# A change to a kernel

A Trainium2 kernel in raw Bass. Each change is traced through the code before it is run; then its result is given, and at the end why.

## The inputs

From the reference program:

~~~python
kernel_name = 'mk_flamingo_gated_d4_seqx_r8_c29ca9'
~~~

The reference program's inputs, by name, type and shape:

~~~text
x: float32 [16, 56, 256]
ctx_512: float32 [16, 1500, 64]
g_xattn: float32 [4]
g_ffn: float32 [4]
L0_xattn_Wq: float32 [256, 256]
L0_xattn_Wkv_expand: float32 [512, 64]
L0_xattn_Wout: float32 [256, 256]
L0_ffn_Wg: float32 [16, 256]
L0_ffn_W1: float32 [16, 176, 256]
L0_ffn_W2: float32 [16, 256, 176]
L0_ffn_W3: float32 [16, 176, 256]
L0_ffn_W1s: float32 [352, 256]
L0_ffn_W2s: float32 [256, 352]
L0_ffn_W3s: float32 [352, 256]
L1_xattn_Wq: float32 [2048, 256]
L1_xattn_w_kc_q: float32 [16, 128, 192]
L1_xattn_w_kc_kv: float32 [16, 128, 64]
L1_xattn_W_qr: float32 [16, 192, 64]
L1_xattn_W_kr: float32 [16, 64, 64]
L1_xattn_Wo: float32 [256, 2048]
L1_ffn_weight: float8_e4m3fn [256, 256]
L1_ffn_weight_scale: float32 []
L1_ffn_input_scale: bfloat16 []
L2_xattn_Wq: float32 [2048, 256]
L2_xattn_w_kc_q: float32 [16, 128, 192]
L2_xattn_w_kc_kv: float32 [16, 128, 64]
L2_xattn_W_qr: float32 [16, 192, 64]
L2_xattn_W_kr: float32 [16, 64, 64]
L2_xattn_Wo: float32 [256, 2048]
L2_ffn_router_w: float32 [256, 8]
L2_ffn_gate_w: float32 [8, 256, 512]
L2_ffn_up_w: float32 [8, 256, 512]
L2_ffn_down_w: float32 [8, 512, 256]
L3_xattn_Wq: float32 [2048, 256]
L3_xattn_w_kc_q: float32 [16, 128, 192]
L3_xattn_w_kc_kv: float32 [16, 128, 64]
L3_xattn_W_qr: float32 [16, 192, 64]
L3_xattn_W_kr: float32 [16, 64, 64]
L3_xattn_Wo: float32 [256, 2048]
L3_ffn_router_w: float32 [16, 256]
L3_ffn_expert_bias: float32 [16]
L3_ffn_gate_proj: float32 [16, 256, 224]
L3_ffn_up_proj: float32 [16, 256, 224]
L3_ffn_down_proj: float32 [16, 224, 256]
~~~

## The kernel

This version passes the check below. Parts that the changes do not touch are left out, as marked.

~~~python
from contextlib import ExitStack
import numpy as np
import concourse.bass as bass
from concourse import mybir
FP32 = mybir.dt.float32
F32R = mybir.dt.float32r
BF16 = mybir.dt.bfloat16
U8 = mybir.dt.uint8
I32 = mybir.dt.int32
ALU = mybir.AluOpType
ACT = mybir.ActivationFunctionType
AX = mybir.AxisListType
B, S, H, L, D = 16, 56, 256, 1500, 64
NH, K, CQ = 16, 128, 192
T = B * S
NT = T // 128
KC = H // 128
HALF = T // 2
NP = NH // 2
KP = 125
NC = L // KP
SB = 500
NS = L // SB
CG = NC // NS
# ... lines 25 to 30 stand in the diff
        self.eng, self.sem, self.n = eng, sem, 0
    def mark(self, ins):
        self.n += 1
        ins.then_inc(self.sem, 1)
    def link(self, ins):
        self.mark(ins)
        self.eng.wait_ge(self.sem, self.n)
# ... lines 38 to 41 left out
        self.used, self.turn = [0, 0], 0
    def start(self):
        self.turn = 1 - self.turn
# ... lines 45 to 50 left out
        for sem in self.sets[1 - self.turn][:self.used[1 - self.turn]]:
            sp.sem_clear(sem)
class Stage:
# ... lines 54 to 61 left out
    def sb(self, name, shape, dt=FP32):
        return self.stack.enter_context(self.nc.sbuf_tensor(f"{self.name}_{name}", shape, dt))
    def sem(self, name):
        if not self.started:
            self.started = True
            self.semaphores.start()
        return self.semaphores.take()
# ... lines 69 to 72 left out
def load_inputs(nc, G):
    with Stage(nc, "load") as st:
        loaded, k0_done, tanh_done = st.sem("loaded"), st.sem("k0_done"), st.sem("tanh_done")
        k0 = st.sb("k0", [128, T])
        with nc.Block() as block:
# ... lines 78 to 90 left out
            def _(dve):
# ... lines 92 to 94 left out
                dve.tensor_tensor(G["k0"][:, 1, :], k0[:, :], G["k0"][:, 0, :].bitcast(FP32),
                                  ALU.subtract).then_inc(k0_done, 1)
class Rotation:
    def __init__(self, G, st):
        self.G = G
        self.cosT, self.sinT = st.sb("cosT", [128, L]), st.sb("sinT", [128, L])
        self.cosN, self.sinN = st.sb("cosN", [KP, NC * D]), st.sb("sinN", [KP, NC * D])
# ... lines 102 to 130 stand in the diff
        sp.dma_start(self.G["kvt_lo"][rows, :], self.lo[:, u, :].bitcast(FP32)).then_inc(self.out_t[u], 16)
    def wait_stored(self, sp):
        for u in range(2):
            sp.wait_ge(self.out_t[u], B // 4 * 32)
            sp.wait_ge(self.out_n[u], B // 4 * 16)
    def sines(self, pool, i, m, u):
        pool.wait_ge(self.in_n[u], i * 16 + 16)
        pool.tensor_tensor(self.cm[:, u], self.cn[:, u], self.sinN[:, :].unsqueeze(1).broadcast_to([KP, 2, NC * D]),
                           ALU.mult).then_inc(self.sin_n, 1)
        pool.wait_ge(self.in_t[u], i * 32 + 32)
        pool.tensor_tensor(self.cs[:, u, :], self.cs[:, u, :], self.sinT[:, :], ALU.mult).then_inc(self.sin_t, 1)
    def cosines(self, dve, i, m, u):
        dve.wait_ge(self.in_t[u], i * 32 + 32)
        dve.tensor_tensor(self.ct[:, u, :], self.ct[:, u, :], self.cosT[:, :], ALU.mult).then_inc(self.cos_t, 1)
# ... lines 145 to 175 stand in the diff
        if l == 0:
            shapes = {"wq": [HD, NH, H], "wk": [HD, NH, D], "wv": [HD, NH, D], "wo": [HD, NH, H]}
        else:
            shapes = {"wqr": [D, NH, CQ], "wkr": [D, NH, D], "wc": [K, NH, CQ] if l == 2 else [CQH, 2, NH, K],
                      "wq": [K, NH, H], "wv": [K, NH, D], "wo": [K, NH, H]}
        self.tiles = {n: st.sb(n, shape) for n, shape in shapes.items()}
        self.sources = {n: G[f"L{l}_{n}"] for n in shapes}
    def __getitem__(self, n):
        return self.tiles[n]
    def load(self, sp, loaded):
        for n, tile in self.tiles.items():
            sp.dma_start(tile[:], self.sources[n]).then_inc(loaded, 16)
    def wait(self, sp, loaded):
        sp.wait_ge(loaded, 16 * len(self.tiles))
def normalise(nc, G, name, W=None):
    x, xT, PS, ident = G["x"], G["xT"], G["PS"], G["ident"]
# ... lines 192 to 240 left out
def fold_small(nc, G, W, A, Bm):
    PS = G["PS"]
    wq, wk, wv, wo = (W[n] for n in ("wq", "wk", "wv", "wo"))
# ... lines 244 to 277 left out
def fold_latent(nc, G, l, W, A, Bm, Q=None, N=None):
    PS = G["PS"]
    rotated = Q is not None
    wq, wqr, wkr, wv, wo, wc = (W[n] for n in ("wq", "wqr", "wkr", "wv", "wo", "wc"))
    with Stage(nc, f"fold{l}") as st:
        M = None if rotated else st.sb("M", [K, NH, D])
        Nn = N if rotated else st.sb("N", [CQH, 2, NH, D])
        n_ready, b_ready, m_ready, a_ready = (st.sem(n) for n in ("n_ready", "b_ready", "m_ready", "a_ready"))
        n_done, b_done, m_done, a_high, a_done = (
            st.sem(n) for n in ("n_done", "b_done", "m_done", "a_high", "a_done"))
        with nc.Block() as block:
# ... lines 289 to 292 left out
            def _(pe):
                for g in range(4):
                    for h in range(4 * g, 4 * g + 4):
                        for c in range(2):
                            o = (c * 4 + h % 4) * D
                            last = pe.matmul(PS[g][0:CQH, o:o + D], wqr[:, h, CQH * c:CQH * c + CQH], wkr[:, h, :],
# ... lines 299 to 307 stand in the diff
                    for h in range(NH):
                        if h < 4:
                            pe.wait_ge(n_done, h + 1)
                        else:
# ... lines 312 to 369 left out
    PS, xT = G["PS"], G["xT"]
# ... lines 371 to 391 left out
def store_groups(sp, G, q_all, groups, lo_done, stored):
    for n in range(1, len(groups), 2):
        p, e = groups[n]
        sp.wait_ge(lo_done, 2 * n + 2)
        b0, c0 = B // 2 * e, 2 * (p - 1) * S
# ... lines 397 to 400 left out
def split_queries(block, PS, q_all, groups, q_ready, hi_done, lo_done):
    def places(n, p, e, odd):
        src = PS[n % 4][64 * odd:64 * odd + 64, 0:HALF].rearrange("p (b s) -> p b s", s=S)
# ... lines 404 to 406 left out
    def _(act):
        for n, (p, e) in enumerate(groups):
            act.wait_ge(q_ready, n + 1)
            for odd in range(2):
                src, hi, _ = places(n, p, e, odd)
# ... lines 412 to 420 left out
    PS, xT = G["PS"], G["xT"]
# ... lines 422 to 509 left out
def attend_short(nc, G, q_all, ctxT):
    PS, ident, k0, v0 = G["PS"], G["ident"], G["k0"], G["v0"]
    SCALE = float(H // NH) ** -0.5
    W0 = 4 * 128
    with Stage(nc, "att0") as st:
        mask = st.sb("mask", [128, NT, S])
        qst = st.sb("qst", [128, 2, NH * S], F32R)
        pw = st.sb("p", [128, 2, (NT - 1) * S + 128])
        pT = st.sb("pT", [S, 2, T])
        mx, rs = st.sb("mx", [128, 2, NT]), st.sb("rs", [128, 2, NT])
# ... lines 520 to 523 left out
        mask_in, s_ready, masked, maxed, centred, exp_done, summed, inverted = (
            st.sem(n) for n in ("mask_in", "s_ready", "masked", "maxed", "centred", "exp_done", "summed", "inverted"))
        q_in = [st.sem(f"q_in{s}") for s in range(2)]
        t_ready, t_copied, o_ready, o_scaled, c_ready, c_copied, placed = (
            st.sem(n) for n in ("t_ready", "t_copied", "o_ready", "o_scaled", "c_ready", "c_copied", "placed"))
        rot = Rotation(G, st)
        def pairs(eng, step):
            def two(i, first):
# ... lines 532 to 534 left out
        with nc.Block() as block:
# ... lines 536 to 555 left out
            def _(pe):
                def scores(m, first):
                    for s in range(2):
                        pe.wait_ge(q_in[s], m * 16 + 16)
                        if not first:
                            pe.wait_ge(masked, 2 * m + s - 1)
                        for t in range(NT):
                            for part in range(2):
                                last = pe.matmul(PS[s][:, t * S:t * S + S], qst[:, s, 128 * t:128 * t + 128],
                                                 k0[:, part, bass.ds((2 * m + s) * S, S)],
                                                 start=part == 0, stop=part == 1)
                        last.then_inc(s_ready, 1)
# ... lines 568 to 603 left out
            def _(dve):
                dve.wait_ge(mask_in, 16)
                dve.wait_ge(rot.tables, 64)
                def step(i, m, u, first, fresh):
# ... lines 608 to 618 left out
                    if not first:
                        rot.lows(dve, m - 1, 1 - u)
                    for s in range(2):
                        n = 2 * m + s + 1
                        dve.wait_ge(exp_done, n)
                        dve.tensor_reduce(rs[:, s, :], p[s], AX.X, ALU.add).then_inc(summed, 1)
                        dve.wait_ge(summed, n)
                        dve.reciprocal(rs[:, s, :], rs[:, s, :]).then_inc(inverted, 1)
                    for s in range(2):
                        n = 2 * m + s + 1
                        dve.wait_ge(inverted, n)
                        dve.wait_ge(o_ready, n)
# ... lines 631 to 637 stand in the diff
            def _(act):
                def step(i, m, u, first, fresh):
                    for s in range(2):
                        act.wait_ge(centred, 2 * m + s + 1)
                        act.activation(p[s], p[s], ACT.Exp, scale=SCALE).then_inc(exp_done, 1)
                    for s in range(2):
                        for g, (a, z) in enumerate(((0, W0), (W0, T))):
                            act.wait_ge(t_ready, 2 * (2 * m + s) + g + 1)
                            act.activation(pT[:, s, a:z], PS[2 + g][0:S, 0:z - a], ACT.Copy).then_inc(t_copied, 1)
                    for s in range(2):
                        if not first:
                            act.wait_ge(placed, 4 * m)
                        act.wait_ge(c_ready, 2 * m + s + 1)
                        for odd in range(2):
                            copy_context(act, PS[6 + s], cT[:, s], odd, c_copied)
                    rot.highs(act, i, m, u, fresh)
                pairs(act, step)
            @block.gpsimd
# ... lines 656 to 661 stand in the diff
                        pool.wait_ge(c_copied, 2 * (2 * m + s) + 2)
                        for odd in range(2):
                            place_context(pool, ctxT, cT[:, s], (2 * m + s) * S, odd, placed)
                            pool.wait_ge(placed, 2 * (2 * m + s) + odd + 1)
                def step(i, m, u, first, fresh):
                    rot.sines(pool, i, m, u)
                    if not first:
                        pool.wait_ge(rot.sin_t, m + 1)
                        place(m - 1)
                pairs(pool, step)
                pool.wait_ge(rot.sin_t, B // 2)
                place(B // 2 - 1)
def copy_context(act, bank, cT, odd, c_copied):
    n = (NT + 1 - odd) // 2
    tiles = cT.rearrange("p h s -> p (h s)").rearrange("p (t r) -> p t r", r=128)
    act.activation(tiles[:, odd:NT:2, :], bank[64 * odd:64 * odd + D, 0:128 * n].rearrange("p (t r) -> p t r", r=128),
                   ACT.Copy).then_inc(c_copied, 1)
# ... lines 679 to 941 stand in the diff
        o_ready, x_done = st.sem("o_ready"), st.sem("x_done")
        with nc.Block() as block:
            @block.sync
            def _(sp):
                Stage.semaphores.clear_earlier(sp)
            @block.tensor
            def _(pe):
                for t in range(NT):
                    for h in range(NP):
                        last = pe.matmul(PS[t][:, 0:H], ctxT[:, h, 128 * t:128 * t + 128], Bm[:, h, :],
                                         start=h == 0, stop=h == NP - 1)
                    last.then_inc(o_ready, 1)
# ... lines 954 to 959 left out
def route(nc, G, l, E, top, kind, rows, groups_per_expert):
    PS, xT, ident = G["PS"], G["xT"], G["ident"]
    with Stage(nc, f"route{l}") as st:
        wr, tie = st.sb("wr", [128, KC, E]), st.sb("tie", [128, E * E])
        bias = st.sb("bias", [128, E])
# ... lines 965 to 968 left out
        in_w, lg_ready, to_exp, exp_done, chain, comb_ready, tr_ready, tr_copied, stored = (
# ... lines 970 to 974 left out
        with nc.Block() as block:
# ... lines 976 to 999 left out
            def _(act):
                act.wait_ge(to_exp, 1)
                act.activation(e[:, :, :], (lg if kind == "sigmoid" else e)[:, :, :], ACT.Exp,
                               scale=-1.0 if kind == "sigmoid" else 1.0).then_inc(exp_done, 1)
# ... lines 1004 to 1054 left out
def experts(nc, G, l, chunks, group_rows, W):
    PS, xT, x, ident = G["PS"], G["xT"], G["x"], G["ident"]
    GU = 2 * KC * 128
    groups = 128 // group_rows
    with Stage(nc, f"moe{l}") as st:
        raw = st.sb("raw", [128, 2, GU + H])
# ... lines 1061 to 1075 left out
        def emit(eng, chunk):
            chunk(0, 0, True, True)
            chunk(0, 1, False, True)
            done = (chunks - 1) // 2
            with eng.Fori(1, done) as i:
                for s in range(2):
                    chunk(i, s, False, True)
            for c in range(2 * done, chunks):
                chunk(done, c % 2, False, c < chunks - 1)
# ... lines 1085 to 1222 left out
def quantised_linear(nc, G, W):
    PS, xT, x = G["PS"], G["xT"], G["x"]
    with Stage(nc, "fp8") as st:
        w8, wi, wm = st.sb("w8", [128, KC, H], U8), st.sb("wi", [128, KC, H], I32), st.sb("wm", [128, KC, H], I32)
        wv, w2, wb = st.sb("wv", [128, KC, H]), st.sb("w2", [128, KC, H]), st.sb("wb", [128, KC, H], BF16)
        s16, sf, ws = st.sb("s16", [128, 1], BF16), st.sb("sf", [128, 1]), st.sb("ws", [128, 1])
        rs, sw = st.sb("rs", [128, 1]), st.sb("sw", [128, 1])
        y, step, q = st.sb("y", [128, KC, T]), st.sb("step", [128, KC, T]), st.sb("q", [128, KC, T], BF16)
        weights_in, in_w, chain, w_ready, q_ready, o_ready, x_done = (
# ... lines 1232 to 1280 left out
        self.all = tensor[:, :]
    def __getitem__(self, i):
        return self.all[:, 512 * i:512 * i + 512]
MOE = {
# ... lines 1285 to 1289 left out
def program(nc, G, out):
    with ExitStack() as stack:
        def sb(name, shape, dt=FP32):
            return stack.enter_context(nc.sbuf_tensor(name, shape, dt))
# ... lines 1294 to 1300 stand in the diff
        G["PS"] = Banks(stack.enter_context(nc.psum_tensor("banks", [128, 8 * 512], FP32)))
        Stage.semaphores = Semaphores(nc, stack)
        for l in range(4):
            attention(nc, G, l)
        feed_forward(nc, G, 3, None)
        with Stage(nc, "store") as st:
            stored = st.sem("stored")
# ... lines 1308 to 1313 left out
def feed_forward(nc, G, l, W):
# ... lines 1315 to 1317 left out
    else:
        E, top, kind, rows, width = MOE[l]
# ... lines 1320 to 1322 left out
def attention(nc, G, l):
    with Stage(nc, f"keep{l}") as keep:
        Bm = keep.sb("B", [128, NP, H])
# ... lines 1326 to 1328 left out
        with Stage(nc, f"mats{l}") as st:
            if l == 2:
                Q, N = st.sb("Q", [128, 2, NH, KC, CQ], F32R), st.sb("N", [CQH, 2, NH, D])
            else:
                A = st.sb("A", [128, KC, NH, D])
            with Stage(nc, f"weights{l}") as weights:
                W = FoldWeights(G, weights, l)
# ... lines 1336 to 1340 left out
                elif l == 2:
                    fold_latent(nc, G, l, W, None, Bm, Q, N)
                else:
                    fold_latent(nc, G, l, W, A, Bm)
            q_all = st.sb("q", [128, B, NH, S], F32R)
            if l == 2:
                rotated_queries(nc, G, Q, N, q_all)
            else:
                queries(nc, G, l, A, q_all)
# ... lines 1350 to 1356 stand in the diff
def rope_tables(length, dim):
    inv = (1.0 / np.float32(10000.0) ** (np.arange(0, dim, 2, dtype=np.float32) / np.float32(dim))).astype(np.float32)
    f = np.arange(length, dtype=np.float32)[:, None] * inv[None, :]
# ... lines 1360 to 1430 left out
    arrays, G = {}, {}
    for name, a in laid_out({k: np.asarray(v) for k, v in inputs.items()}).items():
        arrays[f"{name}_dram"] = a
        G[name] = nc.dram_tensor(f"{name}_dram", a.shape, mybir.dt.from_np(a.dtype), kind="ExternalInput").ap()
# ... lines 1435 to 1438 left out
~~~

## The check

Each version is built for the chip and then run in the instruction-level simulator with its race detector on. The run must end, and the outputs must be finite and agree with the reference within bounds. A version can fail by a data race, a semaphore race, a deadlock, NaN or inf, wrong values, a read of memory that it has not written, or a refusal by the build. The simulator fills memory that was never written with NaN and refuses most reads of bytes that still belong to an earlier tile. The race detector takes semaphore waits and drains, with what follows from them, as order. Queue order serves between TensorE's matmuls and transposes, except in the row-tile case below; on another engine it does not order a compute instruction's write after an earlier compute instruction's read, whatever the distance. It also counts as data races, when nothing orders them, two engines on one PSUM bank and 32-partition quadrant, reads included; two matmuls from different row tiles of one tiling mode into one bank and quadrant; and two Pool instructions in which different Q7 cores both read or both write the same 16 partitions, the cores being counted from each operand's start partition. A wait on an engine's compute instruction covers its earlier compute instructions. Most reads of SBUF or PSUM bytes last written under another tensor's name are refused, padding included.

## Change 1, to the kernel above

~~~diff
--- before.py
+++ after.py
@@ -25,6 +25,11 @@
 CQH = CQ // 2
 EPS = 1e-5
 FP8_MAX = 448.0
+DV = D + 1
+HH = NH // 2
+UNITS = 12
+PIECES = 2 * NT
+Q4 = L // 4
 PARTS = ((0, 0), (0, 1), (1, 0))
 class Count:
     def __init__(self, eng, sem):
@@ -102,29 +107,29 @@
         self.ct, self.cs = st.sb("ct", [128, 2, L]), st.sb("cs", [128, 2, L])
         self.hi, self.lo = st.sb("hi", [128, 2, L], F32R), st.sb("lo", [128, 2, L], F32R)
         self.cn, self.cm = st.sb("cn", [KP, 2, 2, NC * D]), st.sb("cm", [KP, 2, 2, NC * D])
-        self.vs = st.sb("vs", [KP, 2, 2, NC, 2, D], F32R)
+        self.vs = st.sb("vs", [KP, 2, 2, NC, DV])
         self.tables = st.sem("tables")
         self.in_t, self.in_n = ([st.sem(f"{n}{u}") for u in range(2)] for n in ("in_t", "in_n"))
         self.out_t, self.out_n = ([st.sem(f"{n}{u}") for u in range(2)] for n in ("out_t", "out_n"))
-        (self.sin_n, self.sin_t, self.cos_n, self.cos_t, self.sum_t, self.sum_n, self.hi_t, self.hi_n, self.lo_t,
-         self.lo_n) = (st.sem(n) for n in ("sin_n", "sin_t", "cos_n", "cos_t", "sum_t", "sum_n", "hi_t", "hi_n",
-                                           "lo_t", "lo_n"))
+        (self.ones, self.sin_n, self.sin_t, self.cos_n, self.cos_t, self.sum_t, self.sum_n, self.hi_t, self.lo_t) = (
+            st.sem(n) for n in ("ones", "sin_n", "sin_t", "cos_n", "cos_t", "sum_t", "sum_n", "hi_t", "lo_t"))
     def load_tables(self, sp):
         for dst, src in ((self.cosT, "cosT"), (self.sinT, "sinT"), (self.cosN, "cosN"), (self.sinN, "sinN")):
             sp.dma_start(dst[:, :], self.G[src]).then_inc(self.tables, 16)
     def load(self, sp, m, u, fresh):
         if not fresh:
             sp.wait_ge(self.lo_t, m - 1)
-            sp.wait_ge(self.lo_n, m - 1)
+            sp.wait_ge(self.sum_n, 2 * m - 2)
         rows = bass.ds(m * 128, 128)
         sp.dma_start(self.cn[:, u], self.G["ctxN"][bass.ds(m * 2, 2)].rearrange("b p n -> p b n")
                      ).then_inc(self.in_n[u], 16)
         sp.dma_start(self.ct[:, u, :], self.G["ctxT"][rows, :]).then_inc(self.in_t[u], 16)
         sp.dma_start(self.cs[:, u, :], self.G["ctxTs"][rows, :]).then_inc(self.in_t[u], 16)
     def store(self, sp, m, u):
-        sp.wait_ge(self.lo_n, m + 1)
+        sp.wait_ge(self.ones, 1)
+        sp.wait_ge(self.sum_n, 2 * m + 2)
         sp.dma_start(self.G["kvn"][bass.ds(m * 2, 2)].rearrange("b p n -> p b n"),
-                     self.vs[:, u].rearrange("p b c h d -> p b (c h d)").bitcast(FP32)).then_inc(self.out_n[u], 16)
+                     self.vs[:, u].rearrange("p b c d -> p b (c d)")).then_inc(self.out_n[u], 16)
         sp.wait_ge(self.lo_t, m + 1)
         rows = bass.ds(m * 128, 128)
         sp.dma_start(self.G["kvt_hi"][rows, :], self.hi[:, u, :].bitcast(FP32)).then_inc(self.out_t[u], 16)
@@ -145,31 +150,29 @@
         dve.wait_ge(self.sin_n, m + 1)
         dve.tensor_tensor(self.cn[:, u], self.cn[:, u], self.cosN[:, :].unsqueeze(1).broadcast_to([KP, 2, NC * D]),
                           ALU.mult).then_inc(self.cos_n, 1)
-    def sums(self, dve, m, u):
+    def one_columns(self, pool):
+        pool.memset(self.vs[:, :, :, :, D:DV], 1.0).then_inc(self.ones, 1)
+    def sums(self, dve, i, m, u, fresh):
         dve.wait_ge(self.cos_t, m + 1)
         dve.wait_ge(self.sin_t, m + 1)
         dve.tensor_tensor(self.ct[:, u, :], self.ct[:, u, :], self.cs[:, u, :], ALU.add).then_inc(self.sum_t, 1)
         dve.wait_ge(self.cos_n, m + 1)
+        if not fresh:
+            dve.wait_ge(self.out_n[u], i * 16)
         cn, cm = (v[:, u].rearrange("p b (c e d) -> p (b c) e d", e=2, d=D // 2) for v in (self.cn, self.cm))
+        rows = self.vs[:, u].rearrange("p b c d -> p (b c) d")
         for e in range(2):
-            dve.tensor_tensor(cn[:, :, e], cn[:, :, e], cm[:, :, 1 - e], ALU.add).then_inc(self.sum_n, 1)
+            dve.tensor_tensor(rows[:, :, D // 2 * e:D // 2 * e + D // 2], cn[:, :, e], cm[:, :, 1 - e],
+                              ALU.add).then_inc(self.sum_n, 1)
     def highs(self, act, i, m, u, fresh):
         if not fresh:
             act.wait_ge(self.out_t[u], i * 32)
-            act.wait_ge(self.out_n[u], i * 16)
         act.wait_ge(self.sum_t, m + 1)
         act.activation(self.hi[:, u, :], self.ct[:, u, :], ACT.Copy).then_inc(self.hi_t, 1)
-        act.wait_ge(self.sum_n, m * 2 + 2)
-        act.activation(self.vs[:, u].rearrange("p b c h d -> p (b c) h d")[:, :, 0, :],
-                       self.cn[:, u].rearrange("p b (c d) -> p (b c) d", d=D), ACT.Copy).then_inc(self.hi_n, 1)
     def lows(self, dve, m, u):
         dve.wait_ge(self.hi_t, m + 1)
         dve.tensor_tensor(self.lo[:, u, :], self.ct[:, u, :], self.hi[:, u, :].bitcast(FP32),
                           ALU.subtract).then_inc(self.lo_t, 1)
-        dve.wait_ge(self.hi_n, m + 1)
-        parts = self.vs[:, u].rearrange("p b c h d -> p (b c) h d")
-        dve.tensor_tensor(parts[:, :, 1, :], self.cn[:, u].rearrange("p b (c d) -> p (b c) d", d=D),
-                          parts[:, :, 0, :].bitcast(FP32), ALU.subtract).then_inc(self.lo_n, 1)
 class FoldWeights:
     def __init__(self, G, st, l):
         HD = H // NH
@@ -299,9 +302,9 @@
                                              start=True, stop=True)
                     last.then_inc(n_ready, 1)
                 for g in range(4):
-                    for h in range(4 * g, 4 * g + 4):
-                        o = h % 4 // 2 * H
-                        last = pe.matmul(PS[4 + g][h % 2 * 64:h % 2 * 64 + 64, o:o + H], wv[:, h, :], wo[:, h, :],
+                    for h in (2 * g, 2 * g + HH, 2 * g + 1, 2 * g + 1 + HH):
+                        o, r = h % 2 * H, h // HH * 64
+                        last = pe.matmul(PS[4 + g][r:r + 64, o:o + H], wv[:, h, :], wo[:, h, :],
                                          start=True, stop=True)
                     last.then_inc(b_ready, 1)
                 if rotated:
@@ -631,7 +634,7 @@
                         dve.tensor_tensor(oc[:, s, 0:NT, :], PS[4 + s][:, 0:NT * D].rearrange("p (t d) -> p t d", t=NT),
                                           rs[:, s, :].unsqueeze(2).broadcast_to([128, NT, D]),
                                           ALU.mult).then_inc(o_scaled, 1)
-                    rot.sums(dve, m, u)
+                    rot.sums(dve, i, m, u, fresh)
                 pairs(dve, step)
                 rot.lows(dve, B // 2 - 1, 1)
             @block.scalar
@@ -656,6 +659,7 @@
             def _(pool):
                 pool.memset(oc[:, :, NT, :], 0.0).then_inc(pad_done, 1)
                 pool.memset(pw[:, :, NT * S:], 0.0).then_inc(pad_done, 1)
+                rot.one_columns(pool)
                 pool.wait_ge(rot.tables, 64)
                 def place(m):
                     for s in range(2):
@@ -679,263 +683,227 @@
 def place_context(pool, ctxT, cT, at, odd, placed):
     pool.tensor_copy(ctxT[64 * odd:64 * odd + 64, :, bass.ds(at, S)],
                      cT.rearrange("p (h two) s -> p two h s", two=2)[:, odd]).then_inc(placed, 1)
-def attend_long(nc, G, l, q_all, ctxT):
-    PS, ident = G["PS"], G["ident"]
-    PST, PSO = PS[6], PS[7]
-    GROUPS = ((0, 2), (2, 4), (4, 7))
-    SLOT = (0, 1, 2, 3, 0, 1, 2, 3, 4, 0, 1, 2, 3, 4)
-    HC = NC // 2
-    SUMS = {2: (0, 0), 3: (0, HC), 4: (1, 0), 5: (1, HC), 0: (2, 0), 1: (2, HC)}
-    N = B * NT
+def attend_long(nc, G, l, ctxT):
+    PS = G["PS"]
     with Stage(nc, f"att{l}") as st:
-        qst = st.sb("qst", [128, 2, NH * S], F32R)
-        kst = st.sb("kst", [128, 2, 2, L], F32R)
-        vst = st.sb("vst", [KP, 2, NC, 2 * D], F32R)
-        p = st.sb("p", [128, 2, L])
-        raw = st.sb("raw", [KP, NS, CG, 128])
-        pT = st.sb("pT", [KP, 2, 5, NC, 128], F32R)
-        nm = st.sb("nm", [128, 2])
-        sums, rs = st.sb("sums", [128, 2, NT]), st.sb("rs", [128, NT])
-        low = st.sb("low", [D, 384])
-        cu, rsb = st.sb("cu", [D, 2, T]), st.sb("rsb", [D, 2, T])
-        qk_in, v_in = ([st.sem(f"{n}{s}") for s in range(2)] for n in ("qk_in", "v_in"))
-        s_ready, max_ready, exp_done, t_ready, raw_ready, mid_ready, act_high, dve_high, pool_low, dve_low = (
-            st.sem(n) for n in ("s_ready", "max_ready", "exp_done", "t_ready", "raw_ready", "mid_ready", "act_high",
-                                "dve_high", "pool_low", "dve_low"))
-        o_ready, half_copied, o_added, inverted, spread, spread_copied, placed = (
-            st.sem(n) for n in ("o_ready", "half_copied", "o_added", "inverted", "spread", "spread_copied", "placed"))
-        def emit(eng, steps):
-            steps(0, True, False)
-            with eng.Fori(1, B // 2 - 1) as i:
-                steps(i, False, False)
-            steps(B // 2 - 1, False, True)
+        kh, kl = st.sb("kh", [128, 4, L], F32R), st.sb("kl", [D + 2, 4, L], F32R)
+        v = st.sb("v", [KP, 4, NC, DV])
+        q, qm = st.sb("q", [128, 4, NH * S], F32R), st.sb("qm", [D + 2, 4, NH * S], F32R)
+        p = st.sb("p", [KP, 3, 2, HALF])
+        top = st.sb("top", [128, 2, NT, 2])
+        nm = st.sb("nm", [128, 2, NT])
+        nmh, nml = st.sb("nmh", [NT, 2, 128], F32R), st.sb("nml", [NT, 2, 128], F32R)
+        rr = st.sb("rr", [D + 1, 4, HALF])
+        cu, rsb = st.sb("cu", [128, 2, HALF]), st.sb("rsb", [128, 2, HALF])
+        qk_in, v_in, m_in = ([st.sem(f"{n}{s}") for s in range(4)] for n in ("qk_in", "v_in", "m_in"))
+        ones, st_ready, exp_done, pv_done, mx_ready, mx_done, nm_ready, nt_ready, high_done, low_done = (
+            st.sem(n) for n in ("ones", "st_ready", "exp_done", "pv_done", "mx_ready", "mx_done", "nm_ready", "nt_ready",
+                                "high_done", "low_done"))
+        cu_done, rr_done, placed = (st.sem(n) for n in ("cu_done", "rr_done", "placed"))
+        rs_out, rs_in = ([st.sem(f"{n}{e}") for e in range(2)] for n in ("rs_out", "rs_in"))
+        def emit(eng, batch):
+            for s in range(4):
+                batch(0, s, s, False)
+            with eng.Fori(1, B // 4 - 1) as i:
+                for s in range(4):
+                    batch(i, s, i * 4 + s, False)
+            for s in range(4):
+                batch(B // 4 - 1, s, B - 4 + s, s == 3)
+        def landed(s, b):
+            return (b - s % 4) * 8 + 32
+        def known(n, least):
+            return isinstance(n, int) and n < least
         with nc.Block() as block:
             @block.sync
             def _(sp):
                 Stage.semaphores.clear_earlier(sp)
-                def load(i, s):
-                    b = 2 * i + s
-                    sp.dma_start(qst[:, s, :].bitcast(FP32),
-                                 q_all[bass.ds(b, 1)].rearrange("b p n -> (b p) n")).then_inc(qk_in[s], 16)
+                sp.wait_ge(ones, 1)
+                def load(s, b):
                     for half in range(2):
-                        for part, src in enumerate(("kvt_hi", "kvt_lo")):
-                            sp.dma_start(kst[64 * half:64 * half + 64, s, part, :].bitcast(FP32),
-                                         G[src][bass.ds(b * D, D), :]).then_inc(qk_in[s], 16)
-                    sp.dma_start(vst[:, s].rearrange("p c d -> p (c d)").bitcast(FP32),
+                        sp.dma_start(kh[64 * half:64 * half + 64, s, :].bitcast(FP32),
+                                     G["kvt_hi"][bass.ds(b * D, D), :]).then_inc(qk_in[s], 16)
+                    rows = G["q"][bass.ds(b, 1)].rearrange("b p n -> (b p) n")
+                    sp.dma_start(q[:, s, :].bitcast(FP32), rows).then_inc(qk_in[s], 16)
+                    sp.dma_start(qm[0:D, s, :].bitcast(FP32), rows[0:D, :]).then_inc(qk_in[s], 16)
+                    sp.dma_start(kl[0:D, s, :].bitcast(FP32),
+                                 G["kvt_lo"][bass.ds(b * D, D), :]).then_inc(qk_in[s], 16)
+                    sp.dma_start(v[:, s].rearrange("p c d -> p (c d)"),
                                  G["kvn"][bass.ds(b, 1)].rearrange("b p n -> (b p) n")).then_inc(v_in[s], 16)
+                def shifts(s, b):
+                    sp.wait_ge(low_done, b + 1)
+                    for r, part in enumerate((nmh, nml)):
+                        sp.dma_start(qm[D + r:D + r + 1, s, :].rearrange("o (t p) -> o t p", t=NT).bitcast(FP32),
+                                     part[:, s % 2, :].bitcast(FP32)).then_inc(m_in[s], 16)
+                def scales(e, s, b):
+                    hh = 2 * b + e
+                    sp.wait_ge(rr_done, hh + 1)
+                    if not known(b, 2):
+                        sp.wait_ge(placed, hh - 3)
+                    sp.dma_start(G["rs"][bass.ds(hh, 1), :], rr[D:D + 1, (2 * s + e) % 4, :]).then_inc(rs_out[e], 16)
+                    sp.wait_ge(rs_out[e], b * 16 + 16)
+                    sp.dma_start(rsb[64 * e:64 * e + 64, s % 2, :],
+                                 G["rs"][bass.ds(hh, 1), :].broadcast_to([64, HALF])).then_inc(rs_in[e], 16)
+                def batch(i, s, b, last):
+                    if not known(b, 1):
+                        sp.wait_ge(pv_done, UNITS * b)
+                    if not (isinstance(i, int) and i and s > 1):
+                        load((s + 2) % 4, b + 2)
+                    if not known(b, 1):
+                        scales(1, s - 1, b - 1)
+                    scales(0, s, b)
+                    if not last:
+                        shifts((s + 1) % 4, b + 1)
                 load(0, 0)
-                load(0, 1)
-                with sp.Fori(1, B // 2) as i:
-                    for s in range(2):
-                        sp.wait_ge(o_ready, 3 * (2 * i + s - 1))
-                        load(i, s)
+                load(1, 1)
+                shifts(0, 0)
+                emit(sp, batch)
+                scales(1, 3, B - 1)
             @block.tensor
             def _(pe):
-                def scores(j, over):
-                    s, t = j // NT % 2, j % NT
-                    for c in over:
-                        for part in range(2):
-                            last = pe.matmul(PS[3 * (j % 2) + c][:, 0:SB], qst[:, s, 128 * t:128 * t + 128],
-                                             kst[:, s, part, SB * c:SB * c + SB], start=part == 0, stop=part == 1)
-                    if over[-1] == NS - 1:
-                        last.then_inc(s_ready, 1)
-                def weigh(i, j, which, over):
-                    g, c0 = SUMS[which]
-                    done = 2 * i + j // NT - (1 if g == 2 else 0)
-                    s = (j // NT + (1 if g == 2 else 0)) % 2
-                    t0, t1 = GROUPS[g]
-                    first = SLOT[t0 + NT * s]
-                    if c0 + over[0] == 0:
-                        if g == 0:
-                            pe.wait_ge(v_in[s], 16 * (i + 1))
-                        pe.wait_ge(pool_low, 2 * (done * NT + t1))
-                        pe.wait_ge(dve_low, done * NT + t1)
-                        if not (isinstance(done, int) and done == g == 0):
-                            pe.wait_ge(o_added, 3 * done + g)
-                        if g == 2:
-                            pe.wait_ge(spread_copied, 2 * (done + 1))
-                    for c in over:
-                        c += c0
-                        for part in range(2):
-                            last = pe.matmul(PSO[:, 0:128 * (t1 - t0)], vst[:, s, c, :],
-                                             pT[:, part, first:first + t1 - t0, c, :],
-                                             start=c == part == 0, stop=c == NC - 1 and part == 1)
-                    if c == NC - 1:
-                        last.then_inc(o_ready, 1)
-                def spread_sums(done, g):
-                    if g == 0:
-                        pe.wait_ge(inverted, done)
-                        pe.wait_ge(o_added, 3 * done - 1)
-                    else:
-                        pe.wait_ge(spread_copied, 2 * done - 1)
-                    for t in range(4 * g, min(4 * g + 4, NT)):
-                        last = pe.matmul(PSO[:, t % 4 * 128:t % 4 * 128 + 128],
-                                         rs[:, t:t + 1].broadcast_to([128, 128]), ident[:, :], start=True, stop=True)
-                    last.then_inc(spread, 1)
-                def steps(i, first, last_pair):
-                    for j in range(2 * NT):
-                        n = i * 2 * NT + j
-                        t = j % NT
-                        start = first and j < NT
-                        ahead = not (last_pair and j >= 2 * NT - 2)
-                        weighs = t in SUMS and not (start and t < 2)
-                        for g in range(NS):
-                            if g == 0:
-                                pe.wait_ge(exp_done, n + 1)
-                            if g == 2:
-                                pe.wait_ge(mid_ready, n + 1)
-                            elif not (first and j == g == 0):
-                                pe.wait_ge(raw_ready, 2 * n + g)
-                            for c in range(CG * g, CG * g + CG):
-                                last = pe.transpose(PST[0:KP, c % CG * 128:c % CG * 128 + 128],
-                                                    p[:, j % 2, KP * c:KP * c + KP], ident[:, :])
-                            last.then_inc(t_ready, 1)
-                            if g == 0 and ahead:
-                                if (j + 2) % NT == 0:
-                                    m = i + (j + 2) // (2 * NT)
-                                    pe.wait_ge(qk_in[(j + 2) // NT % 2], m * 80 + 80)
-                                scores(j + 2, (0, 1))
-                            if g == 1:
-                                if ahead:
-                                    scores(j + 2, (2,))
-                                if weighs:
-                                    weigh(i, j, t, range(2))
-                            if g == 2 and weighs:
-                                weigh(i, j, t, range(2, HC))
-                            if g > 0 and t == NT - 1:
-                                spread_sums(2 * i + j // NT + 1, g - 1)
-                pe.wait_ge(qk_in[0], 80)
-                scores(0, (0, 1, 2))
-                scores(1, (0, 1, 2))
-                emit(pe, steps)
-                for t in range(2):
-                    weigh(B // 2, t, t, range(HC))
+                def scores(s, b, u):
+                    e, j = u // 6, u % 6
+                    if not (known(b, 1) and u < 2):
+                        pe.wait_ge(exp_done, UNITS * b + u - 1)
+                    for part in range(2):
+                        if u == 0 and part == 1:
+                            pe.wait_ge(m_in[s], landed(s, b))
+                        for c in (2 * j, 2 * j + 1):
+                            k, rhs = (kh[:, s, :], q[:, s, :]) if part == 0 else (kl[:, s, :], qm[:, s, :])
+                            last = pe.matmul(PS[2 * (u % 2) + c % 2][0:KP, 0:HALF], k[:, KP * c:KP * c + KP],
+                                             rhs[:, HALF * e:HALF * e + HALF], start=part == 0, stop=part == 1)
+                    last.then_inc(st_ready, 1)
+                def top_scores(s, b, n):
+                    t, h = n // 2, n % 2
+                    if n == 0:
+                        pe.wait_ge(qk_in[s], (b - s) * 20 + 80)
+                        if not known(b, 1):
+                            pe.wait_ge(low_done, b)
+                    if not (known(b, 1) and n == 0):
+                        pe.wait_ge(mx_done, PIECES * b + n)
+                    for c in range(2):
+                        o = (2 * h + c) * Q4
+                        last = pe.matmul(PS[6 + c][:, 0:Q4 + 1], q[:, s, 128 * t:128 * t + 128],
+                                         kh[:, s, min(o, L - Q4 - 1):min(o, L - Q4 - 1) + Q4 + 1], start=True, stop=True)
+                    last.then_inc(mx_ready, 1)
+                def turn(s, b):
+                    pe.wait_ge(nm_ready, b + 1)
+                    pe.matmul(PS[6][0:NT, 0:128], nm[:, s % 2, :], G["ident"][:, :], start=True,
+                              stop=True).then_inc(nt_ready, 1)
+                def weigh(s, b, u):
+                    e, j = u // 6, u % 6
+                    pe.wait_ge(exp_done, UNITS * b + u + 1)
+                    if u == 0:
+                        pe.wait_ge(v_in[s], (b - s) * 4 + 16)
+                    if j == 0 and not known(b, 1):
+                        pe.wait_ge(cu_done, 2 * b + e - 1)
+                        pe.wait_ge(rr_done, 2 * b + e - 1)
+                    for c in (2 * j, 2 * j + 1):
+                        last = pe.matmul(PS[4 + e][0:DV, 0:HALF], v[:, s, c, :], p[:, u % 3, c % 2, :],
+                                         start=c == 0, stop=c == NC - 1)
+                    last.then_inc(pv_done, 1)
+                def batch(i, s, b, last):
+                    for u in range(UNITS):
+                        if u < UNITS - 1:
+                            scores(s, b, u + 1)
+                        elif not last:
+                            scores((s + 1) % 4, b + 1, 0)
+                        if not last and u < NT:
+                            top_scores((s + 1) % 4, b + 1, 2 * u)
+                        if not last and u == 8:
+                            turn((s + 1) % 4, b + 1)
+                        weigh(s, b, u)
+                        if not last and u < NT:
+                            top_scores((s + 1) % 4, b + 1, 2 * u + 1)
+                for n in range(PIECES):
+                    top_scores(0, 0, n)
+                turn(0, 0)
+                scores(0, 0, 0)
+                emit(pe, batch)
             @block.vector
             def _(dve):
-                def row_max(j, n):
-                    dve.wait_ge(s_ready, n + 1)
-                    dve.tensor_reduce(nm[:, j % 2:j % 2 + 1], banks(PS, 3 * (j % 2)), AX.XY, ALU.max,
-                                      negate=True).then_inc(max_ready, 1)
-                def copy_middle(n, very_first):
-                    if not very_first:
-                        dve.wait_ge(dve_low, n)
-                    dve.wait_ge(t_ready, 3 * n + 2)
-                    dve.tensor_copy(raw[:, 1], PST[0:KP, :].rearrange("p (c r) -> p c r", c=CG)).then_inc(mid_ready, 1)
-                def split(n, j, g):
-                    o, sl = slice(CG * g, CG * g + CG), SLOT[j]
-                    if g == 2:
-                        dve.wait_ge(raw_ready, 2 * n + 2)
-                    else:
-                        dve.wait_ge(mid_ready, n + 1)
-                    dve.tensor_copy(pT[:, 0, sl, o, :], raw[:, g]).then_inc(dve_high, 1)
-                    if g == 1:
-                        dve.wait_ge(dve_high, 2 * n + 2)
-                        dve.tensor_tensor(pT[:, 1, sl, o, :], raw[:, g], pT[:, 0, sl, o, :].bitcast(FP32),
-                                          ALU.subtract).then_inc(dve_low, 1)
-                def add_halves(done, s, g):
-                    t0, t1 = GROUPS[g]
-                    if g == 0 and not (isinstance(done, int) and done < 2):
-                        dve.wait_ge(placed, 2 * (done - 1))
-                    dve.wait_ge(half_copied, 3 * done + g + 1)
-                    dve.tensor_tensor(cu[:, s, 128 * t0:128 * t1], PSO[0:D, 0:128 * (t1 - t0)],
-                                      low[:, 0:128 * (t1 - t0)], ALU.add).then_inc(o_added, 1)
-                def steps(i, first, last_pair):
-                    for j in range(2 * NT):
-                        n = i * 2 * NT + j
-                        t, s = j % NT, j // NT
-                        if t == 2 and not (first and s == 0):
-                            add_halves(2 * i + s - 1, 1 - s, 2)
-                        if t in (4, 6):
-                            add_halves(2 * i + s, s, t // 2 - 2)
-                        if t == NT - 1:
-                            if not (first and s == 0):
-                                dve.wait_ge(spread, 2 * (2 * i + s))
-                            dve.wait_ge(exp_done, n + 1)
-                            dve.reciprocal(rs[:, :], sums[:, s, :]).then_inc(inverted, 1)
-                        copy_middle(n, first and j == 0)
-                        if not (last_pair and j >= 2 * NT - 2):
-                            row_max(j, n + 2)
-                        split(n, j, 2)
-                        split(n, j, 1)
-                row_max(0, 0)
-                row_max(1, 1)
-                emit(dve, steps)
-                add_halves(B - 1, 1, 2)
+                def tops(s, b, over):
+                    for n in over:
+                        dve.wait_ge(mx_ready, PIECES * b + n + 1)
+                        dve.tensor_reduce(top[:, s % 2, n // 2, n % 2:n % 2 + 1],
+                                          PS.all[:, 6 * 512:8 * 512].rearrange("p (c k) -> p c k", c=2)[:, :, 0:Q4 + 1],
+                                          AX.XY, ALU.max).then_inc(mx_done, 1)
+                def shift(s, b):
+                    dve.wait_ge(mx_done, PIECES * b + PIECES)
+                    dve.tensor_reduce(nm[:, s % 2, :], top[:, s % 2], AX.X, ALU.max, negate=True).then_inc(nm_ready, 1)
+                def low(s, b):
+                    dve.wait_ge(high_done, b + 1)
+                    if not known(b, 2):
+                        dve.wait_ge(m_in[(s + 2) % 4], landed(s + 2, b - 2))
+                    dve.tensor_tensor(nml[:, s % 2, :], PS[6][0:NT, 0:128], nmh[:, s % 2, :].bitcast(FP32),
+                                      ALU.subtract).then_inc(low_done, 1)
+                def scale(e, s, b):
+                    dve.wait_ge(pv_done, UNITS * b + 6 * e + 6)
+                    if not known(b, 2):
+                        dve.wait_ge(rs_out[e], 16 * (b - 1))
+                    dve.reciprocal(rr[D:D + 1, (2 * s + e) % 4, :], PS[4 + e][D:D + 1, 0:HALF]).then_inc(rr_done, 1)
+                def batch(i, s, b, last):
+                    if not known(b, 1):
+                        scale(1, s - 1, b - 1)
+                    if not last:
+                        tops((s + 1) % 4, b + 1, range(0, 10))
+                    scale(0, s, b)
+                    if not last:
+                        tops((s + 1) % 4, b + 1, range(10, PIECES))
+                        shift((s + 1) % 4, b + 1)
+                        low((s + 1) % 4, b + 1)
+                tops(0, 0, range(PIECES))
+                shift(0, 0)
+                low(0, 0)
+                emit(dve, batch)
+                scale(1, 3, B - 1)
             @block.scalar
             def _(act):
-                def exps(j, n):
-                    act.wait_ge(max_ready, n + 1)
-                    act.activation(p[:, j % 2, :].rearrange("p (c k) -> p c k", c=NS), banks(PS, 3 * (j % 2)),
-                                   ACT.Exp, bias=nm[:, j % 2:j % 2 + 1],
-                                   accum_out=sums[:, j // NT % 2, j % NT:j % NT + 1]).then_inc(exp_done, 1)
-                def copy(n, j, g, very_first):
-                    if not very_first:
-                        act.wait_ge(pool_low, 2 * n - 1 + g // 2)
-                    act.wait_ge(t_ready, 3 * n + g + 1)
-                    act.activation(raw[:, g], PST[0:KP, :].rearrange("p (c r) -> p c r", c=CG),
-                                   ACT.Copy).then_inc(raw_ready, 1)
-                def high(n, j):
-                    act.wait_ge(raw_ready, 2 * n + 1)
-                    act.activation(pT[:, 0, SLOT[j], 0:CG, :], raw[:, 0], ACT.Copy).then_inc(act_high, 1)
-                def half(done, g):
-                    t0, t1 = GROUPS[g]
-                    if not (isinstance(done, int) and done == g == 0):
-                        act.wait_ge(o_added, 3 * done + g)
-                    act.wait_ge(o_ready, 3 * done + g + 1)
-                    act.activation(low[:, 0:128 * (t1 - t0)], PSO[D:2 * D, 0:128 * (t1 - t0)],
-                                   ACT.Copy).then_inc(half_copied, 1)
-                def copy_spread(done, s, g):
-                    a, z = 512 * g, min(512 * g + 512, T)
-                    if g == 0 and not (isinstance(done, int) and done <= 2):
-                        act.wait_ge(placed, 2 * (done - 2))
-                    act.wait_ge(spread, 2 * (done - 1) + g + 1)
-                    act.activation(rsb[:, s, a:z], PSO[0:D, 0:z - a], ACT.Copy).then_inc(spread_copied, 1)
-                def steps(i, first, last_pair):
-                    for j in range(2 * NT):
-                        n = i * 2 * NT + j
-                        t, s = j % NT, j // NT
-                        if t == 2 and not (first and s == 0):
-                            half(2 * i + s - 1, 2)
-                        if t in (4, 6):
-                            half(2 * i + s, t // 2 - 2)
-                        copy(n, j, 0, first and j == 0)
-                        if t == 0 and not (first and s == 0):
-                            copy_spread(2 * i + s, 1 - s, 1)
-                        if not (last_pair and j == 2 * NT - 1):
-                            exps(j + 1, n + 1)
-                        if t == NT - 1:
-                            copy_spread(2 * i + s + 1, s, 0)
-                        high(n, j)
-                        copy(n, j, 2, first and j == 0)
+                def exps(b, u):
+                    act.wait_ge(st_ready, UNITS * b + u + 1)
+                    if not (known(b, 1) and u < 3):
+                        act.wait_ge(pv_done, UNITS * b + u - 2)
+                    a = 2 * (u % 2)
+                    act.activation(p[:, u % 3],
+                                   PS.all[0:KP, a * 512:a * 512 + 1024].rearrange("p (c k) -> p c k", c=2)[:, :, 0:HALF],
+                                   ACT.Exp).then_inc(exp_done, 1)
+                def numerators(e, s, b):
+                    act.wait_ge(pv_done, UNITS * b + 6 * e + 6)
+                    if not known(b, 2):
+                        act.wait_ge(placed, 2 * b + e - 3)
+                    act.activation(cu[64 * e:64 * e + 64, s % 2, :], PS[4 + e][0:D, 0:HALF],
+                                   ACT.Copy).then_inc(cu_done, 1)
+                def high(s, b):
+                    act.wait_ge(nt_ready, b + 1)
+                    if not known(b, 2):
+                        act.wait_ge(m_in[(s + 2) % 4], landed(s + 2, b - 2))
+                    act.activation(nmh[:, s % 2, :], PS[6][0:NT, 0:128], ACT.Copy).then_inc(high_done, 1)
+                def batch(i, s, b, last):
+                    for u in range(1, UNITS):
+                        exps(b, u)
+                        if u == 9 and not last:
+                            high((s + 1) % 4, b + 1)
+                        if u == 1 and not known(b, 1):
+                            numerators(1, s - 1, b - 1)
+                        if u == 7:
+                            numerators(0, s, b)
+                    if not last:
+                        exps(b + 1, 0)
+                high(0, 0)
                 exps(0, 0)
-                emit(act, steps)
-                copy_spread(B, 1, 1)
-                half(B - 1, 2)
+                emit(act, batch)
+                numerators(1, 3, B - 1)
             @block.gpsimd
             def _(pool):
-                def steps(i, first, last_pair):
-                    for j in range(2 * NT):
-                        n = i * 2 * NT + j
-                        for g in (0, 2):
-                            o, sl = slice(CG * g, CG * g + CG), SLOT[j]
-                            pool.wait_ge(*((act_high, n + 1) if g == 0 else (dve_high, 2 * n + 1)))
-                            pool.tensor_tensor(pT[:, 1, sl, o, :], raw[:, g], pT[:, 0, sl, o, :].bitcast(FP32),
-                                               ALU.subtract).then_inc(pool_low, 1)
-                        if j % NT in (2, 3) and not (first and j < NT):
-                            place(2 * i + j // NT, (j // NT + 1) % 2, 2 * (n + 1), j % NT - 2)
-                def place(done, s, lows, odd):
-                    pool.wait_ge(o_added, 3 * done)
-                    pool.wait_ge(spread_copied, 2 * done)
-                    pool.wait_ge(pool_low, lows)
-                    a, r = (m[:, s, :].rearrange("p (h two s) -> p two h s", two=2, s=S)[:, odd] for m in (cu, rsb))
-                    pool.tensor_tensor(ctxT[64 * odd:64 * odd + 64, :, bass.ds((done - 1) * S, S)], a, r,
-                                       ALU.mult).then_inc(placed, 1)
-                    pool.wait_ge(placed, 2 * (done - 1) + odd + 1)
-                emit(pool, steps)
-                place(B, 1, 2 * N, 0)
-                place(B, 1, 2 * N, 1)
-def banks(PS, first):
-    return PS.all[:, first * 512:(first + NS) * 512].rearrange("p (c k) -> p c k", c=NS)[:, :, 0:SB]
+                pool.memset(kl[D:D + 2, :, :].bitcast(FP32), 1.0).then_inc(ones, 1)
+                def place(e, s, b):
+                    pool.wait_ge(cu_done, 2 * b + e + 1)
+                    pool.wait_ge(rs_in[e], b * 16 + 16)
+                    a, r = (m[64 * e:64 * e + 64, s % 2, :].rearrange("p (h s) -> p h s", s=S) for m in (cu, rsb))
+                    pool.tensor_tensor(ctxT[64 * e:64 * e + 64, :, bass.ds(b * S, S)], a, r, ALU.mult).then_inc(placed, 1)
+                def batch(i, s, b, last):
+                    for e in range(2):
+                        place(e, s, b)
+                emit(pool, batch)
 def project_out(nc, G, l, Bm, ctxT):
     PS, x = G["PS"], G["x"]
     with Stage(nc, f"out{l}") as st:
@@ -1294,7 +1262,8 @@
         G["comb"] = nc.dram_tensor("comb_rows", [19 * 11, T], FP32, kind="Internal").ap()
         G["kvt_hi"] = nc.dram_tensor("kvt_hi", [B * D, L], FP32, kind="Internal").ap()
         G["kvt_lo"] = nc.dram_tensor("kvt_lo", [B * D, L], FP32, kind="Internal").ap()
-        G["kvn"] = nc.dram_tensor("kvn", [B, KP, NC * 2 * D], FP32, kind="Internal").ap()
+        G["kvn"] = nc.dram_tensor("kvn", [B, KP, NC * DV], FP32, kind="Internal").ap()
+        G["rs"] = nc.dram_tensor("rs_rows", [2 * B, HALF], FP32, kind="Internal").ap()
         G["q"] = nc.dram_tensor("q_rows", [B, 128, NH * S], FP32, kind="Internal").ap()
         G["x"], G["xT"] = sb("x", [128, NT, H]), sb("xT", [128, KC, T])
         G["ident"], G["gate"], G["tanh"] = sb("ident", [128, 128]), sb("gate", [128, 8]), sb("tanh", [128, 8])
@@ -1350,7 +1319,7 @@
         with Stage(nc, f"ctx{l}") as st:
             ctxT = st.sb("ctxT", [128, NP, T])
             if l:
-                attend_long(nc, G, l, G["q"], ctxT)
+                attend_long(nc, G, l, ctxT)
             else:
                 attend_short(nc, G, G["q"], ctxT)
             project_out(nc, G, l, Bm, ctxT)
~~~

### Trace

1. Hunks in order.
 - Constants: DV=65, HH=8, UNITS=12, PIECES=14, Q4=375.
 - `Rotation`: `vs` becomes FP32 [125,2,2,12,65] with a ones column; `hi_n` and `lo_n` go, `ones` comes; the `load`, `store`, `sums` waits change.
 - `fold_latent`: output-fold heads pair as (h, h+8) in banks 4 to 7.
 - `attend_short`: passes `i, fresh` to `sums` and adds the Pool memset.
 - `attend_long`: rewritten. Banks 0-3 hold transposed scores, 4-5 sums, 6-7 maxima and the turned shift. There are four input slots and new semaphores.
 - DRAM: `kvn` narrows, `rs` is new. The call drops one argument.

2. Rotation. Each `sums` call adds two to `sum_n`. Loading m reuses the slot of m-2, whose sums end at 2(m-1) = `2 * m - 2`; this matches. `store` waits 2m+2. The removed `out_n` wait in `highs` reappears before the DVE write as `dve.wait_ge(self.out_n[u], i * 16)`, and each u has one such DMA per i. The removed `lo_n` and `hi_n` waits guarded only the removed split. The ones column has one writer, and `sp.wait_ge(self.ones, 1)` precedes the store. These lines close the hunk.

3. Fold. For g=0 the heads are 0, 8, 1, 9: rows 0, 64, 0, 64 and columns 0, 0, 256, 256. Bank 4+g thus holds pairs 2g and 2g+1, which matches `ctxT[64 * e:..., :, ...]` with heads 8e to 8e+7. Every matmul is a complete group, so a later `start=True` clears bits and not data. Layer 0 keeps its old pairing in the printed `place_context`; the call that selects `fold_small` is in left-out lines.

4. Space. Per partition: kh 24000, kl 24000, v 12480, q and qm 14336 each, p 10752, rr 7168, cu and rsb 3584 each, and about 2.2 KB of small tiles. That is about 116 KB, less than the removed tiles (pT alone was 61440, kst 24000). Space is no issue.

5. Do the score banks race? Unit u uses banks 2(u%2) and the next one. `exp_done >= 12b+u-1` means exp u-2 has read them. `p` has three slots, and exp u waits `pv_done >= 12b+u-2`, so weigh u-3 is complete. 12 is a multiple of 3, so slots continue across batches. Closed.

6. Banks 4 and 5: Scalar reads partitions 0-63 and Vector reads partition 64, hence different quadrants. Refilling waits `cu_done` and `rr_done` at 2b+e-1, the count after (b-1,e). Banks 6 and 7: each top piece waits `mx_done` at 14b+n. `turn` follows `nm_ready`; Vector's `low` follows Scalar's `high_done`; the next tops wait `low_done >= b`. Closed.

7. Input slots. `load((s+2)%4, b+2)` replaces batch b-2 after `pv_done >= 12b`, which covers all its use. Five DMAs give 80 per visit, and the wait is `(b-s)*20+80`: b=5, s=1 gives 160, the second visit. `landed(1,5)` is 64, two visits of 32. The last trip skips s=2 and 3, so no batch 16 is loaded. Rows 64 and 65 of kl come from the memset before `ones`; those rows of qm come from `shifts`, awaited through `m_in`.

8. Could the engines deadlock? At u=8 PE waits `nm_ready`; Vector needs pieces 10 to 13, issued by u=6, and `pv_done` of weigh 5, issued earlier. Scalar's `high` follows exp 9, whose scores precede `turn`. At u=11 PE waits `m_in`, which needs SP past `scales(0,s,b)`, requiring only weigh 5 and place (b-2,0). No cycle appears.

9. Numbers. Piece starts are 0, 375, 750 and 1124 with 376 columns, covering all 1500. The shift omits the low key part, but it is identical in numerator and denominator, so it cancels. Query order survives `turn` and the `(t p)` view. The values look right. The `shifts` DMA pairs a [1,7,128] view with [7,128], equal in count; the Trainium skill does not say whether a builder asks for equal ranks.

10. The reciprocal path, buffers first. `rr` slot (2s+e)%4 is reused after two batches, with Vector waiting `rs_out[e] >= 16(b-1)`. `rsb[64e.., s%2]` is rewritten after `placed >= hh-3`, i.e. place of hh-4. The DRAM row is read only after `rs_out[e] >= 16b+16`. Buffers close.

11. Now the count on `rs_in[e]`. Both slots of `rsb` for one e share it, and Pool waits `pool.wait_ge(rs_in[e], b * 16 + 16)`. Can the DMA of batch b+1 be issued while that of batch b is in flight? Take e=0. In batch b, SP issues the broadcast for hh=2b. In batch b+1 SP waits in turn:
 - `pv_done >= 12(b+1)`;
 - for hh=2b+1, `rr_done >= 2b+2`, `placed >= 2b-2` and its `rs_out[1]`;
 - for hh=2b+2, `rr_done >= 2b+3`, `placed >= 2b-1` and `rs_out[0] >= 16(b+2)`.
 `placed >= 2b-1` covers only place (b-1,0), not place (b,0). With b=0 and b=1 the `placed` wait is skipped altogether.

12. Does another path order them? `rr_done` comes from Vector, which waits `pv_done` and `rs_out`, not `rs_in`. `cu_done` comes from Scalar, whose `numerators(0,b+1)` waits `placed >= 2b-1`, again batch b-1. `shifts` depends on `low_done`. `rs_out` counts the DRAM writes only. So nothing waits for the broadcast of batch b before that of b+1 is issued.

13. The Trainium skill's DMA page states that a DMA's sixteen increments come from engines finishing independently, that completion is not first-in first-out per issuing engine, and that two DMAs in flight on one semaphore can satisfy the earlier wait too soon; it asks for one semaphore per in-flight slot. Here the wait for 16 at b=0 can be met partly by the broadcast of b=1, letting Pool read slot 0 of `rsb` early. `qk_in`, `v_in` and `m_in` have one semaphore per slot, and each slot is refilled only after its consumer is done; `rs_in` has no such line.

14. Remaining: `place` writes disjoint halves of ctxT, with operands on the same partitions, so no Q7 conflict appears. `cu` reuse waits `placed >= 2b+e-3`, correct for two slots.

15. Weighing. Arithmetic, banks and buffer reuse close, while the shared `rs_in[e]` is unordered in every layer that calls `attend_long`, first at batches 0 and 1. Its fault is in the increments that can meet a wait; early data in `rsb` would be its consequence. The forecast is a semaphore race on `rs_in`, with unproved shape and operand rules of the builder as the lesser risk.

Verdict before the run: it fails with a semaphore race (chance of passing: 24 in 100).

### Result

The version failed with a semaphore race.

~~~text
SemaphoreRace: SP (I-2961) increments semaphore 167:set1_27 from 16 to 32 and is not ordered after Pool (I-6762)'s wait for it >= 16, which can be met by SP (I-2943) (incremented it to 16) and also by this update: on hardware the wait may pass after either.
~~~

## Trying a fix

Steps 11 to 13 found it: `set1_27` is likely `rs_in[0]`. I-2943 is the broadcast of batch 0, I-2961 that of batch 1, and I-6762 Pool's wait for 16. Each `rsb` slot needs its own semaphore, since its refill already waits for `placed`.

~~~diff
--- before.py
+++ after.py
@@ -701,5 +701,6 @@
                                 "high_done", "low_done"))
         cu_done, rr_done, placed = (st.sem(n) for n in ("cu_done", "rr_done", "placed"))
-        rs_out, rs_in = ([st.sem(f"{n}{e}") for e in range(2)] for n in ("rs_out", "rs_in"))
+        rs_out = [st.sem(f"rs_out{e}") for e in range(2)]
+        rs_in = [[st.sem(f"rs_in{e}{r}") for r in range(2)] for e in range(2)]
         def emit(eng, batch):
             for s in range(4):
@@ -743,5 +744,5 @@
                     sp.wait_ge(rs_out[e], b * 16 + 16)
                     sp.dma_start(rsb[64 * e:64 * e + 64, s % 2, :],
-                                 G["rs"][bass.ds(hh, 1), :].broadcast_to([64, HALF])).then_inc(rs_in[e], 16)
+                                 G["rs"][bass.ds(hh, 1), :].broadcast_to([64, HALF])).then_inc(rs_in[e][s % 2], 16)
                 def batch(i, s, b, last):
                     if not known(b, 1):
@@ -898,5 +899,5 @@
                 def place(e, s, b):
                     pool.wait_ge(cu_done, 2 * b + e + 1)
-                    pool.wait_ge(rs_in[e], b * 16 + 16)
+                    pool.wait_ge(rs_in[e][s % 2], (b - s % 2) * 8 + 16)
                     a, r = (m[64 * e:64 * e + 64, s % 2, :].rearrange("p (h s) -> p h s", s=S) for m in (cu, rsb))
                     pool.tensor_tensor(ctxT[64 * e:64 * e + 64, :, bass.ds(b * S, S)], a, r, ALU.mult).then_inc(placed, 1)
~~~

Batches 0, 2 and 4 on one slot need 16, 32 and 48, as `(b - s % 2) * 8 + 16` gives. Batch b+2 is broadcast only after `placed >= 2b+e+1`, hence after Pool's wait for batch b. The stage takes 31 semaphores, fewer than `attend_short` already takes. Remaining risk is a later fault or a numerical mismatch that the early stop hid; the other recounted orderings hold, so passing is likely. Chance of passing: 82 in 100.

The patched version passed the check.

The run confirms that the two `rs_in` semaphores per half close the race and that the 31 semaphores fit; the patched version was not run on a chip. It cures the fault without adding a wait. It gives up two semaphores, but no overlap and no part of the change. The link from `set1_27` to `rs_in[0]` rested on left-out naming lines. `rs_out` passed unchanged. The try's sentence that each `rsb` slot "needs its own semaphore" is too strong: an SP wait for the full count of the previous broadcast on `rs_in[e]`, before the next one is issued, would also give the order, but it adds a wait.

## Why change 1 failed

When DMAs share a semaphore, an increment that a wait did not count is safe only when ordered after the wait or after the increments it counted. The Trainium skill's DMA page gives the chip's reason: up to 16 engines add their parts independently. A chip could therefore read stale `rsb`; the harm is possible and depends on timing. The replaced kernel carried its sums by PE and `spread_copied`, with no such DMA.

The trace in hindsight. The forecast before the first run was right. Steps 11 to 13 decided it, and the `placed >= 2b-1` count holds. The wait list of step 11 leaves out the `low_done` wait of `shifts`, which step 12 takes up. Its last sentence is false in the step's own count: the `placed` wait is skipped where the argument `b` of `scales` is 0 or 1, so for the second broadcast, that of batch b+1, it is skipped only at b=0. At b=1 SP waits `placed >= 1`, which still does not cover place (1,0). Step 8 is false in "requiring only weigh 5 and place (b-2,0)": `scales(0, s, b)` also waits `rr_done`, and Vector reaches that reciprocal after `tops` 0 to 9 of the next batch, issued by u=4, so no cycle follows. Step 3 rested partly on left-out lines. The pass settles step 9's rank doubt, since the `shifts` DMAs build unchanged. Step 10 used Vector's `rs_out[e]` wait for buffer reuse without asking which increments could meet it. It holds: SP waits for each `rs_out[e]` count before it issues the next DMA on that semaphore, so later increments come after those counted, and the patched version passes with those lines unchanged.

To carry over. When the DMAs of a double-buffered round trip share a semaphore, check that the next DMA on it is issued only after the consumer's wait for the previous one, or after the previous one's full count, the first trips with skipped waits included. `rs_out` meets this with one semaphore for several slots. Where neither order holds, add one, or give each in-flight slot its own semaphore and check again.
